# A change to a kernel

A Trainium2 kernel in raw Bass. Each change is traced through the code before it is run; then its result is given, and at the end why.

## The inputs

The reference program's inputs, by name, type and shape:

~~~text
L0_attn_x: float32 [16, 512, 128]
L0_attn_basis: float32 [128, 128]
L0_attn_q_coeffs: float32 [32, 128]
L0_attn_k_coeffs: float32 [32, 128]
L0_attn_v_coeffs: float32 [32, 128]
L0_attn_o_coeffs: float32 [32, 128]
L0_attn_decay_logit: float32 []
L0_attn_out_scale: float32 []
L0_ffn_router_w: float32 [128, 4]
L0_ffn_router_b: float32 [4]
L0_ffn_load_balancer: float32 [4]
L0_ffn_sw_w1: float32 [128, 512]
L0_ffn_sw_w3: float32 [128, 512]
L0_ffn_sw_w2: float32 [512, 128]
L0_ffn_me_eq_w: float32 [128, 128]
L0_ffn_me_eq_b: float32 [128]
L0_ffn_me_wv: float32 [128, 128]
L0_ffn_me_bv: float32 [128]
L0_ffn_me_wo: float32 [128, 128]
L0_ffn_me_bo: float32 [128]
L0_ffn_me_c1w: float32 [128, 256]
L0_ffn_me_c1b: float32 [256]
L0_ffn_me_c2w: float32 [256, 128]
L0_ffn_me_c2b: float32 [128]
L0_ffn_ce_syn_w: float32 [128, 128]
L0_ffn_ce_syn_b: float32 [128]
L0_ffn_ce_wv: float32 [128, 128]
L0_ffn_ce_bv: float32 [128]
L0_ffn_ce_wo: float32 [128, 128]
L0_ffn_ce_bo: float32 [128]
L0_ffn_ce_n1g: float32 [128]
L0_ffn_ce_n1b: float32 [128]
L0_ffn_ce_f1w: float32 [128, 256]
L0_ffn_ce_f1b: float32 [256]
L0_ffn_ce_f2w: float32 [256, 128]
L0_ffn_ce_f2b: float32 [128]
L0_ffn_ce_n2g: float32 [128]
L0_ffn_ce_n2b: float32 [128]
L0_ffn_ce_gen_w: float32 [128, 128]
L0_ffn_ce_gen_b: float32 [128]
L0_ffn_ml_w1: float32 [128, 512]
L0_ffn_ml_b1: float32 [512]
L0_ffn_ml_w2: float32 [512, 128]
L0_ffn_ml_b2: float32 [128]
~~~

## The kernel

This version passes the check below. Parts that the changes do not touch are left out, as marked.

~~~python
from contextlib import ExitStack
import concourse.bass as bass
from concourse import mybir
F32 = mybir.dt.float32
F32R = mybir.dt.float32r
I32 = mybir.dt.int32
ALU = mybir.AluOpType
ACT = mybir.ActivationFunctionType
AX = mybir.AxisListType
P = 128
GROUPS = 16
T = 512
NT = T // P
PAIRS = GROUPS // 2
C = 32
E = 4
# ... lines 17 to 19 left out
LOADS = [
    [("basisT", P), ("qkT", 4 * C), ("vcT", C), ("ocT", C), ("ce_x0", P + 1), ("ce_wv", P), ("ce_wo", P),
     ("router", E), ("gen_w", P)],
# ... lines 23 to 25 left out
    [("f2w", 2 * P), ("sw_w2", I), ("me_c2w", 2 * P), ("ml_w2", I)],
# ... lines 27 to 39 left out
ROWS = {"gen_b": (0, P), "router_b": (P, E), "balancer": (P + E, E), "decay_logit": (P + 2 * E, 1),
        "out_scale": (P + 2 * E + 1, 1), "me_c2b": (P + 2 * E + 2, P)}
RCOLS = 2 * (P + E + 1)
SPLIT, _at = {}, 0
for _name, _width in (("w1", I), ("w3", I), ("ml", I), ("f1", 2 * P), ("f2", 2 * P), ("sw2", I),
                      ("ml2", I), ("me", 2 * P), ("qk", 4 * C)):
# ... lines 46 to 48 left out
WEIGHT_SPLITS = [(SPLIT["w1"], "sw_w1", 2 * I), (SPLIT["ml"], "ml_w1", I + 2 * P), (SPLIT["f2"], "f2w", 2 * P),
                 (SPLIT["sw2"], "sw_w2", I), (SPLIT["ml2"], "ml_w2", I)]
FIRST_SPLITS = 2
EX_BANK = {3: 0, 0: 1, 2: 1, 1: 0}
TOKW = 2 * P + E
UNITS = ([f"tok{t}" for t in range(NT)] + ["a0", "b0", "c0", "c1", "c2", "c3"]
         + [f"sc{t}" for t in range(NT)] + ["a1", "b1", "f1_0", "f1_1", "a2", "b2", "a3", "b3", "f2", "m0", "m1", "ut"])
NU = len(UNITS)
BANKS = 4
assert 2 * NU % BANKS == 0
class Group:
    def __init__(self, pair, off):
        self.pair, self.off = pair, off
        self.par = off % 2
# ... lines 63 to 66 left out
    def count(self, per, n):
        return self.pair * (2 * per) + (self.off * per + n)
    def half(self, per, n):
# ... lines 70 to 72 left out
    def bank(self, unit):
        return (NU * self.off + UNITS.index(unit)) % BANKS
# ... lines 75 to 80 left out
        eng.wait_ge(sem, value)
def build(nc: bass.Bass, x: bass.AP, weights: bass.AP, vecs: bass.AP, rows: bass.AP, out: bass.AP):
    with ExitStack() as ctx:
        def sb(name, shape, dt=F32):
            return ctx.enter_context(nc.sbuf_tensor(name, shape, dt))
        def sem(name):
            return ctx.enter_context(nc.semaphore(name))
        W = sb("W", [P, WCOLS])
        VEC = sb("VEC", [P, len(VECS)])
# ... lines 90 to 103 stand in the diff
        mask = sb("mask", [P, T])
        scaled = sb("scaled", [P, I])
        table_pick = sb("table_pick", [P, 1])
        power = sb("power", [P, 9])
# ... lines 108 to 114 stand in the diff
        pl = sb("pl", [P, NT, P + E])
        n1 = sb("n1", [P, NT, P])
        Q = sb("Q", [3 * C, T], F32R)
        K = sb("K", [3 * C, T], F32R)
        th = sb("th", [P, NT, T])
        hid = {e: sb(f"hid{e}", [P, k, T]) for e, k in ((0, 4), (3, 4), (1, 2), (2, 2))}
        hidh, hidl = ({e: sb(f"{n}{e}", [P, k, T], F32R) for e, k in ((0, 4), (3, 4), (2, 2))}
                      for n in ("hidh", "hidl"))
        exT = sb("exT", [P, T])
        h2 = sb("h2", [P, T])
        h2h = sb("h2h", [P, T], F32R)
        h2l = sb("h2l", [P, T], F32R)
        u = sb("u", [P, T])
        stats = {k: sb(f"stats_{k}", [P, NT, 6]) for k in "xcu"}
        mv = {k: sb(f"mv_{k}", [P, NT, 2]) for k in "xcu"}
# ... lines 130 to 140 stand in the diff
        coef = [sb(f"coef{k}", [P, NT, E]) for k in range(2)]
        vT = sb("vT", [C, P])
        oT = sb("oT", [C, P])
        ce_x1, ce_x2, me_x1, me_x2 = (sb(name, [P, P + 1]) for name in ("ce_x1", "ce_x2", "me_x1", "me_x2"))
        gen_s = sb("gen_s", [P, P])
        bcast = sb("bcast", [P, 2, P])
        PW = 2 * P + 1
        with ExitStack() as lent:
            bit, expo, pacc, ptry = (lent.enter_context(nc.sbuf_tensor(name, shape, dt)) for name, shape, dt in (
                ("bit", [P, 7, PW], I32), ("expo", [P, PW], I32), ("pacc", [P, PW], F32), ("ptry", [P, PW], F32)))
        pr = sb("pr", [P, NT, T])
        e2 = sb("e2", [P, NT, P])
        sb("rest_of_powers", [P, 10 * PW - 5 * T + 4 * 8])
        gate = sb("gate", [P, 4, T])
        S = [ctx.enter_context(nc.psum_tensor(f"S{b}", [P, T], F32)) for b in range(BANKS)]
        TR = ctx.enter_context(nc.psum_tensor("TR", [P, T], F32))
        EX = [ctx.enter_context(nc.psum_tensor(f"EX{b}", [P, NT, P], F32)) for b in range(2)]
# ... lines 158 to 170 left out
        setup_act = sem("setup_act")
# ... lines 172 to 175 left out
        unit_ready = sem("unit_ready")
# ... lines 177 to 181 left out
        x_split = sem("x_split")
# ... lines 183 to 192 left out
        lean_ready = sem("lean_ready")
        tlean_ready = sem("tlean_ready")
        th_ready = sem("th_ready")
        att_ready = sem("att_ready")
        att_added = sem("att_added")
        hid_high = {e: sem(f"hid_high{e}") for e in (0, 2, 3)}
        hid_low = {e: sem(f"hid_low{e}") for e in (0, 2, 3)}
        ex_summed = sem("ex_summed")
        ex_copied = sem("ex_copied")
        u_stats = sem("u_stats")
# ... lines 203 to 210 stand in the diff
            return W[:, at + first:at + first + (full if width is None else width)]
        def vec(name):
            n = VECS.index(name)
            return VEC[:, n:n + 1]
        def row(name):
            at, width = ROWS[name]
            return ROW[:, at:at + width]
        ALL = [S[0], S[1], S[2], S[3], EX[0], EX[1], ATT]
        flat = [b[:, :] if len(b.shape) == 2 else b[:, :, :].rearrange("p t n -> p (t n)") for b in ALL]
        FIRST = ["ce1", "vT", "oT", "qk", "ce2", "vo", "ce", "ce_b"]
        MM = FIRST + ["me1", "gen", "me2", "gen_b", "me", "me_b"]
        TAKEN = [name for name in MM if name not in ("vT", "oT")]
        bank_of = [n % len(ALL) if n < len(FIRST) else ALL.index(EX[n % 2]) for n in range(len(MM))]
        def prod(name, rows_=P, cols=P):
            return flat[bank_of[MM.index(name)]][0:rows_, 0:cols]
# ... lines 226 to 236 left out
        def _(sp):
            def load_x(g):
                sp.dma_start(X[g.par][:, :, :], x[g.index()].rearrange("(t p) h -> p t h", p=P)) \
                    .then_inc(x_loaded[g.par], DMA_INC)
# ... lines 241 to 244 left out
            def store(g):
                sp.wait_ge(out_ready, g.count(1, 1))
                sp.dma_start(out[g.index()].rearrange("(t p) h -> p t h", p=P), OUT[g.par][:, :, :]) \
                    .then_inc(out_stored[g.par], DMA_INC)
            def turn(g, first, last):
                if not first:
                    store(g.prev())
                if two_more(g):
                    sp.wait_ge(att_added, g.count(1, 1))
# ... lines 254 to 258 left out
        def _(pool):
            steps = [0]
            def const(ins):
                steps[0] += 1
                ins.then_inc(pool_const, 1)
                pool.wait_ge(pool_const, steps[0])
            pool.iota(expo[:, 0:P], [[-1, P]], base=-1, channel_multiplier=1).then_inc(expo_ready, 1)
            pool.iota(expo[:, P:P + 1], [[0, 1]], base=0, channel_multiplier=1).then_inc(expo_ready, 1)
            pool.iota(expo[:, P + 1:PW], [[-1, P]], base=P - 1, channel_multiplier=0).then_inc(expo_ready, 1)
            const(pool.memset(nhalf[:, :], -0.5))
            const(pool.memset(minus1[:, :], -1.0))
            const(pool.memset(eps4[:, :], EPS))
            const(pool.memset(ident[:, :], 0.0))
# ... lines 272 to 280 stand in the diff
                return pool.tensor_tensor(rstd[k][:, :], veps[k][:, :], nhalf[:, :], ALU.pow)
            def norm(k, src, dst, done):
                root(k)
                pool.tensor_tensor(negmean[k][:, :], mv[k][:, :, 0], minus1[:, :], ALU.mult)
                pool.drain()
                for t in range(NT):
                    pool.tensor_scalar(dst[:, t, :], src[:, t, 0:P], negmean[k][:, t:t + 1], rstd[k][:, t:t + 1],
                                       ALU.add, ALU.mult).then_inc(done, 1)
            def norm_x(g):
                pool.wait_ge(x_stats, g.count(1, 1))
                norm("x", X[g.par], xn, x_normed)
            norm_x(Group(0, 0))
            def low_weights(splits):
                for n in splits:
                    first_col, name, width = WEIGHT_SPLITS[n]
                    pool.wait_ge(split_high, n + 1)
                    src = scaled[:, :] if name == "sw_w2" else w(name, 0, width)
# ... lines 298 to 303 stand in the diff
                    part = {3: {0: 1, 2: 2}, 0: {0: 1, 2: 2, 3: 3}}.get(e, {0: 1})[a]
                    pool.wait_ge(hid_high[e], g.count(parts, part))
                    for j in range(a, b):
                        pool.tensor_tensor(hidl[e][:, j, :], hid[e][:, j, :], hidh[e][:, j, :], ALU.subtract) \
                            .then_inc(hid_low[e], 1)
                pool.wait_ge(c_stats, g.count(1, 1))
                norm("c", pl, n1, c_normed)
                if not first:
                    root_u(g.prev())
                if first:
# ... lines 314 to 319 stand in the diff
                low(0, 2, 3)
                low(0, 3, 4)
                if two_more(g):
                    norm_x(Group(g.pair, g.off + 2))
            def root_u(g):
                pool.wait_ge(u_stats, g.count(1, 1))
                root("u").then_inc(u_rstd, 1)
            turns(pool, turn, root_u)
        @block.scalar
        def _(act):
            act.dma_start(ROW[:, :], rows[0:1, :].broadcast_to([P, RCOLS])).then_inc(row_loaded, DMA_INC)
            act.dma_start(VEC[:, :], vecs).then_inc(vec_loaded, DMA_INC)
            act.wait_ge(row_loaded, DMA_INC)
            act.activation(table_pick[:, :], row("decay_logit"), ACT.Gelu)
# ... lines 334 to 340 stand in the diff
                act.wait_ge(w_loaded[LOAD_OF[name]], DMA_INC)
                src = w(name, 0, width)
                if name == "sw_w2":
                    act.mul(scaled[:, :], src, 0.5).then_inc(half_done, 1)
                    act.wait_ge(half_done, 1)
                    src = scaled[:, :]
                act.copy(WH[:, first_col:first_col + width], src).then_inc(split_high, 1)
            act.wait_ge(setup_mm, MM.index("vT") + 1)
# ... lines 349 to 355 stand in the diff
            act.copy(bcast[:, 1, :], vec("n2b").broadcast_to([P, P])).then_inc(setup_act, 1)
            take_x(Group(0, 0))
            high_weights(1)
            def expert_copy(g, n, e, bias):
                act.wait_ge(ex_summed, g.count(2, n))
                src = EX[EX_BANK[e]][:, :, :].rearrange("p t n -> p (t n)")
                if bias is None:
                    ins = act.copy(exT[:, :], src)
                else:
                    ins = act.activation(exT[:, :], src, ACT.Identity, bias=vec(bias))
                ins.then_inc(ex_copied, 1)
            def turn(g, first, last):
                def unit(name):
                    act.wait_ge(unit_ready, g.count(NU, UNITS.index(name) + 1))
                    return S[g.bank(name)], released[g.bank(name)]
                for t in range(NT):
                    tok, _ = unit(f"tok{t}")
                    act.copy(z[:, t, :], tok[:, 0:P]).then_inc(z_taken, 1)
                def half_gate(j):
                    a, _ = unit(f"a{j}")
                    act.activation(th[:, j, :], a[:, :], ACT.Tanh, scale=0.5).then_inc(th_ready, 1)
                def high(e, a, b, unit_name):
                    act.wait_ge(released[g.bank(unit_name)], g.uses_before(unit_name) + 1)
                    act.copy(hidh[e][:, a:b, :], hid[e][:, a:b, :]).then_inc(hid_high[e], 1)
                act.wait_ge(qk_ready, g.count(1, 1))
                act.copy(Q[0:2 * C, :], qk_bank[0:2 * C, :])
                act.copy(Q[2 * C:3 * C, :], qk_bank[0:C, :]).then_inc(qk_high, 1)
                half_gate(0)
                act.copy(K[0:2 * C, :], qk_bank[2 * C:4 * C, :]).then_inc(qk_high, 1)
                for j in range(4):
                    c, free = unit(f"c{j}")
                    act.activation(hid[3][:, j, :], c[:, :], ACT.Gelu, bias=vec(f"ml_b1{j}")).then_inc(free, 1)
                    if first and j == 1:
                        for n in range(FIRST_SPLITS, len(WEIGHT_SPLITS)):
                            high_weights(n)
                act.wait_ge(c_turned, g.count(1, 1))
                act.activation(h2[:, :], TR[:, :], ACT.Identity, bias=vec("n1b"), scale=vec("n1g")) \
                    .then_inc(h2_ready, 1)
                act.wait_ge(h2_ready, g.count(1, 1))
# ... lines 395 to 408 stand in the diff
                expert_copy(g, 1, 3, "ml_b2")
                high(0, 3, 4, "b3")
                if not last:
                    take_x(g.next())
                expert_copy(g, 2, 0, None)
                for j in range(2):
                    m, free = unit(f"m{j}")
                    act.activation(hid[1][:, j, :], m[:, :], ACT.Gelu, bias=me_b[:, j:j + 1]).then_inc(free, 1)
            turns(act, turn, lambda g: None)
        @block.vector
        def _(dve):
            chain = [0]
            def link(ins):
                chain[0] += 1
                ins.then_inc(setup_dve, 1)
                dve.wait_ge(setup_dve, chain[0])
            def x_moments(g):
                dve.wait_ge(x_loaded[g.par], g.half(DMA_INC, DMA_INC))
                for t in range(NT):
                    dve.bn_stats(stats["x"][:, t, :], X[g.par][:, t, :])
                dve.drain()
# ... lines 430 to 438 left out
            def decay_steps(count):
                for _ in range(count):
# ... lines 441 to 443 left out
                    if kind == "power" and n == 0:
                        ins = dve.tensor_scalar(power[:, 0:1], power[:, 8:9], 0.5, 0.5, ALU.mult, ALU.add)
                    elif kind == "power":
                        ins = dve.tensor_tensor(power[:, n:n + 1], power[:, n - 1:n], power[:, n - 1:n], ALU.mult)
                    elif kind == "times":
                        ins = dve.tensor_scalar(ptry[:, :], pacc[:, :], power[:, n:n + 1], None, ALU.mult)
# ... lines 450 to 457 left out
            def product(name):
                assert TAKEN[taken[0]] == name
                dve.wait_ge(setup_mm, MM.index(name) + 1)
                taken[0] += 1
            def took(ins):
                ins.then_inc(setup_took, 1)
                dve.wait_ge(setup_took, taken[0])
            dve.wait_ge(vec_loaded, DMA_INC)
            dve.wait_ge(w_loaded[0], DMA_INC)
            link(dve.tensor_tensor(tokb[:, P:P + E], row("router_b"), row("balancer"), ALU.add))
            decay_steps(1)
            product("ce1")
            dve.tensor_scalar(ce_x1[:, P:P + 1], prod("ce1", cols=P + 1)[:, P:P + 1], vec("ce_bv"), None, ALU.add)
            took(dve.tensor_copy(ce_x1[:, 0:P], prod("ce1")))
            decay_steps(2)
            product("qk")
            qk = slice(SPLIT["qk"], SPLIT["qk"] + 4 * C)
            link(dve.tensor_copy(WH[:, qk], prod("qk", cols=4 * C)))
            took(dve.tensor_tensor(WL[:, qk], prod("qk", cols=4 * C), WH[:, qk], ALU.subtract))
            product("ce2")
            link(dve.tensor_tensor(ce_x2[:, :], prod("ce2", cols=P + 1), w("ce_x0"), ALU.add))
            took(dve.tensor_scalar(ce_x2[:, P:P + 1], ce_x2[:, P:P + 1], vec("ce_bo"), None, ALU.add))
# ... lines 480 to 489 stand in the diff
            decay_steps(1)
            def x_low(g):
                dve.wait_ge(x_high, g.count(1, 1))
                dve.tensor_tensor(xl[g.par][:, :], TR[:, :], xh[g.par][:, :], ALU.subtract).then_inc(x_split, 1)
            x_low(Group(0, 0))
            decay_steps(4)
            def fold_first():
                dve.wait_ge(w_loaded[LOAD_OF["me_x0"]], DMA_INC)
                product("me1")
                dve.tensor_scalar(me_x1[:, P:P + 1], prod("me1", cols=P + 1)[:, P:P + 1], vec("me_bv"), None, ALU.add)
# ... lines 500 to 505 stand in the diff
                took(dve.tensor_copy(me_x2[:, 0:P], prod("me2")))
                product("gen_b")
                took(dve.tensor_tensor(gen_bias[:, :], prod("gen_b"), row("gen_b"), ALU.add))
            def fold_last():
                me = slice(SPLIT["me"], SPLIT["me"] + 2 * P)
                product("me")
                link(dve.tensor_copy(WH[:, me], prod("me", cols=2 * P)))
                took(dve.tensor_tensor(WL[:, me], prod("me", cols=2 * P), WH[:, me], ALU.subtract))
                product("me_b")
                took(dve.tensor_tensor(me_b[:, :], prod("me_b", cols=2),
                                       VEC[:, VECS.index("me_c1b0"):VECS.index("me_c1b0") + 2], ALU.add))
            def finish_mask():
                decay_steps(len(DECAY_STEPS) - decay_at[0])
                dve.wait_ge(decay_step, len(DECAY_STEPS))
                dve.tensor_scalar(mask[:, 0:P], pacc[:, P + 1:PW], pacc[:, P:P + 1], power[:, 8:9],
                                  ALU.mult, ALU.mult)
                dve.tensor_scalar(mask[:, P:2 * P], pacc[:, P + 1:PW], pacc[:, P:P + 1], power[:, 7:8],
                                  ALU.mult, ALU.mult)
                dve.tensor_scalar(mask[:, 2 * P:3 * P], pacc[:, P + 1:PW], pacc[:, P:P + 1], None, ALU.mult)
                link(dve.tensor_scalar(ptry[:, 0:P], expo[:, 0:P], 0.0, None, ALU.is_ge))
                link(dve.tensor_tensor(mask[:, 3 * P:T], pacc[:, 0:P], ptry[:, 0:P], ALU.mult))
            def mix(g, n, e):
                dve.wait_ge(ex_ready, g.count(E, n))
                for t in range(NT):
                    ins = dve.scalar_tensor_tensor(out=OUT[g.par][:, t, :], in0=EX[EX_BANK[e]][:, t, :],
                                                   scalar=coef[g.par][:, t, e:e + 1], in1=OUT[g.par][:, t, :],
                                                   op0=ALU.mult, op1=ALU.add)
                ins.then_inc(ex_taken, 1)
            def expert2_scale(g):
                dve.wait_ge(u_rstd, g.count(1, 1))
                dve.wait_ge(ex_ready, g.count(E, 4))
                for t in range(NT):
                    ins = dve.scalar_tensor_tensor(out=e2[:, t, :], in0=EX[EX_BANK[2]][:, t, :],
                                                   scalar=rstd["u"][:, t:t + 1], in1=gen_bias[:, :],
                                                   op0=ALU.mult, op1=ALU.add)
                ins.then_inc(ex_taken, 1)
            def expert1(g):
                dve.wait_ge(ex_taken, g.count(E, 2))
                mix(g, 3, 1)
            def expert2_add(g):
                dve.wait_ge(ex_taken, g.count(E, 4))
                for t in range(NT):
                    ins = dve.scalar_tensor_tensor(out=OUT[g.par][:, t, :], in0=e2[:, t, :],
# ... lines 549 to 554 stand in the diff
                    ins = dve.bn_stats(stats["u"][:, t, :], S[g.bank("ut")][:, t * P:(t + 1) * P])
                ins.then_inc(released[g.bank("ut")], 1)
            def u_combine(g):
                dve.drain()
                for t in range(NT):
                    ins = dve.bn_aggr(mv["u"][:, t, :], stats["u"][:, t, :])
                ins.then_inc(u_stats, 1)
            def expert0(g):
                dve.wait_ge(ex_taken, g.count(E, 1))
                mix(g, 2, 0)
            def turn(g, first, last):
                def unit(name):
                    dve.wait_ge(unit_ready, g.count(NU, UNITS.index(name) + 1))
                    return S[g.bank(name)], released[g.bank(name)]
                if not first:
                    u_moments(g.prev())
                for t in range(NT):
                    dve.wait_ge(z_taken, g.count(NT, t + 1))
                    dve.tensor_tensor(pl[:, t, :], S[g.bank(f"tok{t}")][:, P:TOKW], tokb[:, :], ALU.add) \
                        .then_inc(released[g.bank(f"tok{t}")], 1)
                    if first:
                        decay_steps(2)
                for t in range(NT):
                    b = g.bank(f"tok{t}")
                    dve.wait_ge(released[b], g.uses_before(f"tok{t}") + 1)
                    dve.bn_stats(stats["c"][:, t, :], pl[:, t, 0:P])
                dve.drain()
# ... lines 582 to 587 stand in the diff
                        sc, free = unit(f"sc{s}")
                        dve.tensor_tensor(pr[:, s, 0:n], sc[:, 0:n], mask[:, T - n:T], ALU.mult).then_inc(free, 1)
                def silu(j):
                    dve.wait_ge(th_ready, g.count(4, j + 1))
                    a, a_free = S[g.bank(f"a{j}")], released[g.bank(f"a{j}")]
                    dve.scalar_tensor_tensor(out=gate[:, j, :], in0=th[:, j, :], scalar=1.0, in1=a[:, :],
                                             op0=ALU.add, op1=ALU.mult).then_inc(a_free, 1)
                    b, b_free = unit(f"b{j}")
                    dve.wait_ge(a_free, g.uses_before(f"a{j}") + 1)
                    dve.tensor_tensor(hid[0][:, j, :], gate[:, j, :], b[:, :], ALU.mult).then_inc(b_free, 1)
                dve.wait_ge(qk_high, g.count(2, 1))
                dve.tensor_tensor(Q[C:2 * C, :], qk_bank[C:2 * C, :], Q[C:2 * C, :], ALU.subtract)
                silu(0)
                dve.wait_ge(qk_high, g.count(2, 2))
                dve.tensor_tensor(K[2 * C:3 * C, :], qk_bank[3 * C:4 * C, :], K[C:2 * C, :], ALU.subtract) \
# ... lines 603 to 605 left out
                    finish_mask()
                masked_scores()
                if first:
                    fold_first()
                if not first:
                    expert0(g.prev())
                    u_combine(g.prev())
                dve.wait_ge(h2_high, g.count(1, 1))
                dve.tensor_tensor(h2l[:, :], h2[:, :], h2h[:, :], ALU.subtract).then_inc(h2_low, 1)
# ... lines 615 to 640 stand in the diff
                wait(dve, out_stored[g.par], g.half(DMA_INC, 0))
                dve.wait_ge(att_ready, g.count(1, 1))
                dve.tensor_tensor(OUT[g.par][:, :, :], ATT[:, :, :], X[g.par][:, :, :], ALU.add) \
                    .then_inc(att_added, 1)
# ... lines 645 to 669 stand in the diff
            def tail(g):
                u_moments(g)
                u_combine(g)
                expert0(g)
                expert1(g)
                expert2_scale(g)
                expert2_add(g)
            turns(dve, turn, tail)
        @block.tensor
        def _(pe):
            done = [0]
            def setup(name, n_out, lhsT, rhs, rows_=P):
                assert MM[done[0]] == name
                before = [n for n in range(done[0]) if bank_of[n] == bank_of[done[0]]]
                if before:
                    after(MM[before[-1]])
                pe.matmul(prod(name, rows_, n_out), lhsT, rhs, start=True, stop=True).then_inc(setup_mm, 1)
                done[0] += 1
# ... lines 688 to 691 left out
            setup("vT", P, w("vcT"), w("basisT"), C)
            setup("oT", P, w("ocT"), w("basisT"), C)
            setup("qk", 4 * C, w("basisT"), w("qkT"))
            after("ce1")
            setup("ce2", P + 1, w("ce_wo"), ce_x1[:, :])
            pe.wait_ge(setup_act, 2)
            setup("vo", P, vT[:, :], oT[:, :])
            def turn_x(g):
                for t in range(NT):
                    pe.wait_ge(x_normed, g.count(NT, t + 1))
                    ins = pe.transpose(TR[:, t * P:(t + 1) * P], xn[:, t, :], ident[:, :])
                ins.then_inc(x_turned, 1)
            pe.wait_ge(pool_const, POOL_CONSTS)
            turn_x(Group(0, 0))
            after("ce2")
            setup("ce", P, ce_x2[:, 0:P], ident[:, :])
            pe.wait_ge(setup_dve, CE_BIAS_LINK)
            setup("ce_b", P, bcast[:, 0, :], ident[:, :])
            def fold_first():
                pe.wait_ge(w_loaded[LOAD_OF["me_x0"]], DMA_INC)
                setup("me1", P + 1, w("me_wv"), w("me_x0"))
                pe.wait_ge(setup_act, ACT_SETUP)
                setup("gen", P, center[:, :], gen_s[:, :])
            def fold_second():
                after("me1")
# ... lines 717 to 722 stand in the diff
                for j in range(2):
                    ins = pe.matmul(flat[bank_of[MM.index("me_b")]][:, j:j + 1], w("me_c1w", j * P, P),
                                    me_x2[:, P:P + 1], start=True, stop=True)
                ins.then_inc(setup_mm, 1)
            pe.wait_ge(setup_act, 3)
            after("ce_b")
            def expert_sum(g, e, parts, col):
                bank = EX[EX_BANK[e]][:, :, :].rearrange("p t n -> p (t n)")
                for j in range(parts):
                    pe.wait_ge(hid_low[e], g.count(parts, j + 1))
                    wh, wl = WH[:, col + j * P:col + (j + 1) * P], WL[:, col + j * P:col + (j + 1) * P]
                    pe.matmul(bank, wh, hidh[e][:, j, :], start=(j == 0), stop=False)
                    pe.matmul(bank, wh, hidl[e][:, j, :], start=False, stop=False)
                    ins = pe.matmul(bank, wl, hidh[e][:, j, :], start=False, stop=(j == parts - 1))
# ... lines 737 to 748 stand in the diff
                for t in range(NT):
                    ins = pe.matmul(EX[EX_BANK[2]][:, t, :], u[:, t * P:(t + 1) * P], gen_c[:, :],
                                    start=True, stop=True)
                ins.then_inc(ex_ready, 1)
            def expert_turn(g, n, e):
                pe.wait_ge(ex_copied, g.count(2, n))
                for t in range(NT):
                    ins = pe.transpose(EX[EX_BANK[e]][:, t, :], exT[:, t * P:(t + 1) * P], ident[:, :])
                ins.then_inc(ex_ready, 1)
            def turn(g, first, last):
                def fill(name):
                    wait(pe, released[g.bank(name)], g.uses_before(name))
                    return S[g.bank(name)]
                def three(name, col, hi, lo):
                    bank = fill(name)
                    wh, wl = WH[:, col:col + P], WL[:, col:col + P]
# ... lines 765 to 778 stand in the diff
                pe.matmul(qk_bank, wl, h, start=False, stop=True).then_inc(qk_ready, 1)
                def gates(j):
                    three(f"a{j}", SPLIT["w1"] + j * P, h, l)
                    three(f"b{j}", SPLIT["w3"] + j * P, h, l)
                if first:
                    fold_first()
                    pe.wait_ge(split_low, 1)
                gates(0)
                if first:
                    pe.wait_ge(split_low, 2)
                for j in range(4):
                    if j == 2 and not first:
                        expert_turn(g.prev(), 2, 0)
                    three(f"c{j}", SPLIT["ml"] + j * P, h, l)
                pe.wait_ge(qk_split, g.count(1, 1))
# ... lines 794 to 799 stand in the diff
                    bank = fill(f"sc{s}")
                    pe.matmul(bank[:, 0:(s + 1) * P], K[:, s * P:(s + 1) * P], Q[:, 0:(s + 1) * P],
                              start=True, stop=True).then_inc(unit_ready, 1)
                gates(1)
                if first:
                    fold_second()
                else:
                    expert1(g.prev())
                    expert2(g.prev())
# ... lines 809 to 811 left out
                b = g.bank(f"sc{NT - 1}")
# ... lines 813 to 825 left out
                else:
                    pe.wait_ge(ex_taken, g.prev().count(E, 3))
                expert_sum(g, 3, 4, SPLIT["ml2"])
                bank = fill("f2")
                for j in range(2):
                    pe.wait_ge(hid_low[2], g.count(2, j + 1))
                    wh, wl = (m[:, SPLIT["f2"] + j * P:SPLIT["f2"] + (j + 1) * P] for m in (WH, WL))
                    pe.matmul(bank[:, :], wh, hidh[2][:, j, :], start=(j == 0), stop=False)
                    pe.matmul(bank[:, :], wh, hidl[2][:, j, :], start=False, stop=False)
                    ins = pe.matmul(bank[:, :], wl, hidh[2][:, j, :], start=False, stop=(j == 1))
                ins.then_inc(unit_ready, 1)
# ... lines 837 to 840 left out
                if not first:
                    pe.wait_ge(ex_taken, g.prev().count(E, 4))
                expert_sum(g, 0, 4, SPLIT["sw2"])
                three("m0", SPLIT["me"], h, l)
                three("m1", SPLIT["me"] + P, h, l)
                b = g.bank("f2")
                pe.wait_ge(released[b], g.uses_before("f2") + 1)
                bank = fill("ut")
                for t in range(NT):
                    ins = pe.transpose(bank[:, t * P:(t + 1) * P], u[:, t * P:(t + 1) * P], ident[:, :])
                ins.then_inc(unit_ready, 1)
            def tail(g):
                expert_turn(g, 2, 0)
# ... lines 854 to 863 stand in the diff
    import numpy as np
    import concourse.bacc as bacc
    from concourse.bass_utils import run_bass_kernel_spmd
    a = {k[7:] if k.startswith("L0_ffn_") else k: np.asarray(v) for k, v in inputs.items()}
    def chunks(m):
        return np.concatenate([m[j * P:(j + 1) * P] for j in range(m.shape[0] // P)], axis=1)
    basis_t = a["L0_attn_basis"].T
    q, k = a["L0_attn_q_coeffs"].T, a["L0_attn_k_coeffs"].T
    packed = {
        "basisT": basis_t, "qkT": np.concatenate([q, q, k, k], axis=1),
        "vcT": a["L0_attn_v_coeffs"].T, "ocT": a["L0_attn_o_coeffs"].T,
        "ce_x0": np.concatenate([a["ce_syn_w"].T, a["ce_syn_b"][:, None]], axis=1),
        "ce_wv": a["ce_wv"], "ce_wo": a["ce_wo"], "router": a["router_w"], "gen_w": a["ce_gen_w"],
        "sw_w1": a["sw_w1"], "sw_w3": a["sw_w3"],
        "me_x0": np.concatenate([a["me_eq_w"].T, a["me_eq_b"][:, None]], axis=1),
        "me_wv": a["me_wv"], "me_wo": a["me_wo"], "me_c1w": a["me_c1w"],
        "ml_w1": a["ml_w1"], "f1w": a["ce_f1w"],
        "f2w": chunks(a["ce_f2w"]), "sw_w2": chunks(a["sw_w2"]), "me_c2w": chunks(a["me_c2w"]),
# ... lines 882 to 890 left out
    row = np.concatenate([a["ce_gen_b"], a["router_b"], a["load_balancer"],
                          a["L0_attn_decay_logit"].reshape(1), a["L0_attn_out_scale"].reshape(1),
                          a["me_c2b"]])
    arrays = {
# ... lines 895 to 897 left out
        "rows": np.ascontiguousarray(row[None, :]),
# ... lines 899 to 902 left out
    out = nc.dram_tensor("out", (GROUPS, T, P), F32, kind="ExternalOutput").ap()
# ... lines 904 to 906 left out
~~~

## The check

Each version is built for the chip and then run in the instruction-level simulator with its race detector on. The run must end, and the outputs must be finite and agree with the reference within bounds. A version can fail by a data race, a semaphore race, a deadlock, NaN or inf, wrong values, a read of memory that it has not written, or a refusal by the build. The simulator fills memory that was never written with NaN and refuses most reads of bytes that still belong to an earlier tile.

## Change 1, to the kernel above

~~~diff
--- before.py
+++ after.py
@@ -90,14 +90,18 @@
         ROW = sb("ROW", [P, RCOLS])
         WH = sb("WH", [P, SCOLS], F32R)
         WL = sb("WL", [P, SCOLS], F32R)
-        tokw = sb("tokw", [P, TOKW])
+        TH = sb("TH", [P, TOKW], F32R)
+        TL = sb("TL", [P, TOKW], F32R)
         tokb = sb("tokb", [P, P + E])
         ident = sb("ident", [P, P])
         center = sb("center", [P, P])
         me_b = sb("me_b", [P, 2])
         gen_c = sb("gen_c", [P, P])
         gen_bias = sb("gen_bias", [P, P])
-        earlier = sb("earlier", [P, E, E])
+        tlean1 = sb("tlean1", [P, NT, E])
+        ones = sb("ones", [P, P], F32R)
+        c2b_high = sb("c2b_high", [P, P], F32R)
+        c2b_rows = sb("c2b_rows", [P, T], F32R)
         minus1 = sb("minus1", [P, NT])
         eps4 = sb("eps4", [P, NT])
         nhalf = sb("nhalf", [P, NT])
@@ -108,7 +112,6 @@
         X = [sb(f"X{k}", [P, NT, P]) for k in range(2)]
         OUT = [sb(f"OUT{k}", [P, NT, P]) for k in range(2)]
         xn = sb("xn", [P, NT, P])
-        xT = [sb(f"xT{k}", [P, T]) for k in range(2)]
         xh = [sb(f"xh{k}", [P, T], F32R) for k in range(2)]
         xl = [sb(f"xl{k}", [P, T], F32R) for k in range(2)]
         z = sb("z", [P, NT, P])
@@ -130,11 +133,6 @@
         negmean = {k: sb(f"negmean_{k}", [P, NT]) for k in "xc"}
         veps = {k: sb(f"veps_{k}", [P, NT]) for k in "xcu"}
         rstd = {k: sb(f"rstd_{k}", [P, NT]) for k in "xcu"}
-        more = sb("more", [P, NT, E, E])
-        same = sb("same", [P, NT, E, E])
-        rank = sb("rank", [P, NT, E])
-        top = sb("top", [P, NT, E])
-        topsum = sb("topsum", [P, NT])
         lean = sb("lean", [P, NT, E])
         tlean = sb("tlean", [P, NT, E])
         half = sb("half", [P, NT, E])
@@ -203,8 +201,9 @@
         u_rstd = sem("u_rstd")
         ex_ready = sem("ex_ready")
         ex_taken = sem("ex_taken")
-        bias1_added = sem("bias1_added")
+        coef_ready = sem("coef_ready")
         route_step = sem("route_step")
+        c2b_ready = sem("c2b_ready")
         out_ready = sem("out_ready")
         def w(name, first=0, width=None):
             at, full = COL[name]
@@ -272,9 +271,8 @@
             const(pool.affine_select(out=ident[:, :], in_=ident[:, :], compare_op=ALU.not_equal, fill=1.0, base=0,
                                      pattern=[[-1, P]], channel_multiplier=1))
             const(pool.tensor_scalar(center[:, :], ident[:, :], 1.0, -1.0 / P, ALU.mult, ALU.add))
-            const(pool.memset(earlier[:, :, :], 0.0))
-            for e in range(1, E):
-                const(pool.memset(earlier[:, e, 0:e], 1.0))
+            const(pool.memset(ones[:, :].bitcast(F32), 1.0))
+            const(pool.memset(c2b_rows[:, :].bitcast(F32), 0.0))
             def root(k):
                 pool.tensor_tensor(veps[k][:, :], mv[k][:, :, 1], eps4[:, :], ALU.add)
                 pool.drain()
@@ -298,6 +296,12 @@
                     cols = slice(first_col, first_col + width)
                     pool.tensor_tensor(WL[:, cols], src, WH[:, cols], ALU.subtract).then_inc(split_low, 1)
             low_weights(range(FIRST_SPLITS))
+            def weigh(g):
+                pool.wait_ge(tlean_ready, g.count(1, 1))
+                pool.tensor_scalar(tlean1[:, :, :], tlean[:, :, :], 1.0, None, ALU.add)
+                pool.drain()
+                pool.tensor_tensor(coef[g.par][:, :, :], tlean1[:, :, :], half[:, :, :], ALU.mult) \
+                    .then_inc(coef_ready, 1)
             def turn(g, first, last):
                 def low(e, a, b):
                     parts = {3: 2, 2: 1, 0: 3}[e]
@@ -314,6 +318,7 @@
                     low_weights(range(FIRST_SPLITS, len(WEIGHT_SPLITS)))
                     norm_x(g.next())
                 low(3, 0, 2)
+                weigh(g)
                 low(3, 2, 4)
                 low(2, 0, 2)
                 low(0, 0, 2)
@@ -334,7 +339,6 @@
             act.activation(power[:, 8:9], row("decay_logit"), ACT.Tanh, scale=0.5).then_inc(decay_tanh, 1)
             def take_x(g):
                 act.wait_ge(x_turned, g.count(1, 1))
-                act.copy(xT[g.par][:, :], TR[:, :])
                 act.copy(xh[g.par][:, :], TR[:, :]).then_inc(x_high, 1)
             def high_weights(n):
                 first_col, name, width = WEIGHT_SPLITS[n]
@@ -349,7 +353,7 @@
             act.copy(vT[:, :], prod("vT", C)).then_inc(setup_act, 1)
             act.wait_ge(setup_mm, MM.index("oT") + 1)
             act.mul(oT[:, :], prod("oT", C), row("out_scale")[0:C]).then_inc(setup_act, 1)
-            act.copy(tokw[:, 2 * P:TOKW], w("router")).then_inc(setup_act, 1)
+            act.copy(TH[:, 2 * P:TOKW], w("router")).then_inc(setup_act, 1)
             high_weights(0)
             act.wait_ge(vec_loaded, DMA_INC)
             act.mul(gen_s[:, :], w("gen_w"), vec("n2g")).then_inc(setup_act, 1)
@@ -395,14 +399,14 @@
                 act.copy(h2h[:, :], h2[:, :]).then_inc(h2_high, 1)
                 half_gate(1)
                 high(3, 0, 2, "c1")
+                act.wait_ge(lean_ready, g.count(1, 1))
+                act.activation(tlean[:, :, :], lean[:, :, :], ACT.Tanh).then_inc(tlean_ready, 1)
                 high(3, 2, 4, "c3")
                 for j in range(2):
                     f, free = unit(f"f1_{j}")
                     act.activation(hid[2][:, j, :], f[:, :], ACT.Relu, bias=vec(f"f1b{j}")).then_inc(free, 1)
                 high(2, 0, 2, "f1_1")
                 high(0, 0, 2, "b1")
-                act.wait_ge(lean_ready, g.count(1, 1))
-                act.activation(tlean[:, :, :], lean[:, :, :], ACT.Tanh).then_inc(tlean_ready, 1)
                 half_gate(2)
                 half_gate(3)
                 high(0, 2, 3, "b2")
@@ -480,10 +484,14 @@
             link(dve.tensor_copy(bcast[:, 0, :], ce_x2[:, P:P + 1].broadcast_to([P, P])))
             assert chain[0] == CE_BIAS_LINK
             product("vo")
-            took(dve.tensor_copy(tokw[:, 0:P], prod("vo")))
+            link(dve.tensor_copy(TH[:, 0:P], prod("vo")))
+            took(dve.tensor_tensor(TL[:, 0:P], prod("vo"), TH[:, 0:P], ALU.subtract))
             decay_steps(2)
             product("ce")
-            took(dve.tensor_copy(tokw[:, P:2 * P], prod("ce")))
+            link(dve.tensor_copy(TH[:, P:2 * P], prod("ce")))
+            took(dve.tensor_tensor(TL[:, P:2 * P], prod("ce"), TH[:, P:2 * P], ALU.subtract))
+            dve.wait_ge(setup_act, 3)
+            dve.tensor_tensor(TL[:, 2 * P:TOKW], w("router"), TH[:, 2 * P:TOKW], ALU.subtract)
             decay_steps(1)
             product("ce_b")
             took(dve.tensor_copy(tokb[:, 0:P], prod("ce_b")))
@@ -500,6 +508,16 @@
                 took(dve.tensor_copy(me_x1[:, 0:P], prod("me1")))
                 product("gen")
                 took(dve.tensor_copy(gen_c[:, :], prod("gen")))
+            def bias_rows():
+                link(dve.tensor_copy(c2b_high[:, :], row("me_c2b")))
+                for at, what in ((0, "high"), (C, "low")):
+                    dst = c2b_rows[at:at + 1, :].rearrange("p (t n) -> p t n", t=NT)
+                    high = c2b_high[at:at + 1, :].unsqueeze(1).broadcast_to([1, NT, P])
+                    full = row("me_c2b")[at:at + 1, :].unsqueeze(1).broadcast_to([1, NT, P])
+                    if what == "high":
+                        dve.tensor_copy(dst, high)
+                    else:
+                        dve.tensor_tensor(dst, full, high, ALU.subtract).then_inc(c2b_ready, 1)
             def fold_second():
                 product("me2")
                 dve.tensor_scalar(me_x2[:, P:P + 1], prod("me2", cols=P + 1)[:, P:P + 1], vec("me_bo"), None, ALU.add)
@@ -549,6 +567,37 @@
                                                    scalar=coef[g.par][:, t, 2:3], in1=OUT[g.par][:, t, :],
                                                    op0=ALU.mult, op1=ALU.add)
                 ins.then_inc(out_ready, 1)
+            def route(g):
+                at, spot = 0, {}
+                for name, width in (("logit", E), ("beats", E * E), ("rank", E), ("top", E), ("topsum", 1)):
+                    spot[name] = TR[:, at:at + NT * width].rearrange("p (t e) -> p t e", t=NT)
+                    at += NT * width
+                logit, beats, rank, top, topsum = spot.values()
+                grid = beats.rearrange("p t (e f) -> p t e f", e=E)
+                done = [0]
+                def step(ins):
+                    done[0] += 1
+                    ins.then_inc(route_step, 1)
+                    dve.wait_ge(route_step, g.count(ROUTE_STEPS, done[0]))
+                def across(mine, other):
+                    return (logit[:, :, other].unsqueeze(2).broadcast_to([P, NT, 2, 2]),
+                            logit[:, :, mine].unsqueeze(3).broadcast_to([P, NT, 2, 2]))
+                lower, upper = slice(0, 2), slice(2, 4)
+                even, odd = logit[:, :, 0:3:2], logit[:, :, 1:4:2]
+                step(dve.tensor_copy(logit, pl[:, :, P:P + E]))
+                dve.memset(beats[:, :, 0:E * E:E + 1], 0.0)
+                dve.tensor_tensor(grid[:, :, lower, upper], *across(lower, upper), ALU.is_gt)
+                dve.tensor_tensor(grid[:, :, upper, lower], *across(upper, lower), ALU.is_ge)
+                dve.tensor_tensor(beats[:, :, 1:12:10], odd, even, ALU.is_gt)
+                step(dve.tensor_tensor(beats[:, :, 4:15:10], even, odd, ALU.is_ge))
+                step(dve.tensor_reduce(rank, grid, AX.X, ALU.add))
+                dve.tensor_scalar(half[:, :, :], rank, 1.5, 0.5, ALU.is_lt, ALU.mult)
+                step(dve.scalar_tensor_tensor(out=top, in0=rank, scalar=1.5, in1=logit,
+                                              op0=ALU.is_lt, op1=ALU.mult))
+                step(dve.tensor_reduce(topsum[:, :, 0], top, AX.X, ALU.add))
+                assert done[0] == ROUTE_STEPS
+                dve.scalar_tensor_tensor(out=lean[:, :, :], in0=topsum.broadcast_to([P, NT, E]), scalar=-0.5,
+                                         in1=logit, op0=ALU.mult, op1=ALU.add).then_inc(lean_ready, 1)
             def u_moments(g):
                 dve.wait_ge(unit_ready, g.count(NU, NU))
                 for t in range(NT):
@@ -582,6 +631,7 @@
                 for t in range(NT):
                     ins = dve.bn_aggr(mv["c"][:, t, :], stats["c"][:, t, :])
                 ins.then_inc(c_stats, 1)
+                route(g)
                 def masked_scores():
                     for s in range(NT):
                         n = (s + 1) * P
@@ -615,26 +665,7 @@
                 silu(1)
                 if first:
                     fold_second()
-                rs = [0]
-                def route(ins):
-                    rs[0] += 1
-                    ins.then_inc(route_step, 1)
-                    dve.wait_ge(route_step, g.count(ROUTE_STEPS, rs[0]))
-                logit = pl[:, :, P:P + E]
-                mine = logit.unsqueeze(3).broadcast_to([P, NT, E, E])
-                other = logit.unsqueeze(2).broadcast_to([P, NT, E, E])
-                route(dve.tensor_tensor(same[:, :, :, :], other, mine, ALU.is_equal))
-                route(dve.tensor_tensor(same[:, :, :, :], same[:, :, :, :],
-                                        earlier[:, :, :].unsqueeze(1).broadcast_to([P, NT, E, E]), ALU.mult))
-                route(dve.tensor_tensor(more[:, :, :, :], other, mine, ALU.is_gt))
-                route(dve.tensor_tensor(more[:, :, :, :], more[:, :, :, :], same[:, :, :, :], ALU.add))
-                route(dve.tensor_reduce(rank[:, :, :], more[:, :, :, :], AX.X, ALU.add))
-                route(dve.scalar_tensor_tensor(out=top[:, :, :], in0=rank[:, :, :], scalar=1.5, in1=logit,
-                                               op0=ALU.is_lt, op1=ALU.mult))
-                route(dve.tensor_reduce(topsum[:, :], top[:, :, :], AX.X, ALU.add))
-                dve.scalar_tensor_tensor(out=lean[:, :, :], in0=topsum[:, :].unsqueeze(2).broadcast_to([P, NT, E]),
-                                         scalar=-0.5, in1=logit, op0=ALU.mult, op1=ALU.add).then_inc(lean_ready, 1)
-                route(dve.tensor_scalar(half[:, :, :], rank[:, :, :], 1.5, 0.5, ALU.is_lt, ALU.mult))
+                    bias_rows()
                 if not first:
                     expert1(g.prev())
                     expert2_scale(g.prev())
@@ -645,25 +676,16 @@
                 if first:
                     fold_last()
                 silu(2)
-                dve.wait_ge(tlean_ready, g.count(1, 1))
-                route(dve.scalar_tensor_tensor(out=coef[g.par][:, :, :], in0=tlean[:, :, :], scalar=1.0,
-                                               in1=half[:, :, :], op0=ALU.add, op1=ALU.mult))
-                assert rs[0] == ROUTE_STEPS
                 silu(3)
                 if not first:
                     expert2_add(g.prev())
                 f2, free = unit("f2")
                 dve.scalar_tensor_tensor(out=u[:, :], in0=f2[:, :], scalar=vec("f2b"), in1=h2[:, :],
                                          op0=ALU.add, op1=ALU.add).then_inc(free, 1)
-                dve.wait_ge(att_added, g.count(1, 1))
-                for t in range(NT):
-                    ins = dve.scalar_tensor_tensor(out=OUT[g.par][:, t, :], in0=row("me_c2b"),
-                                                   scalar=coef[g.par][:, t, 1:2], in1=OUT[g.par][:, t, :],
-                                                   op0=ALU.mult, op1=ALU.add)
-                ins.then_inc(bias1_added, 1)
                 if not last:
                     x_low(g.next())
-                dve.wait_ge(bias1_added, g.count(1, 1))
+                dve.wait_ge(att_added, g.count(1, 1))
+                dve.wait_ge(coef_ready, g.count(1, 1))
                 mix(g, 1, 3)
                 if two_more(g):
                     x_moments(Group(g.pair, g.off + 2))
@@ -717,6 +739,7 @@
                 setup("me2", P + 1, w("me_wo"), me_x1[:, :])
                 setup("gen_b", P, bcast[:, 1, :], w("gen_w"))
             def fold_last():
+                pe.wait_ge(c2b_ready, 1)
                 after("me2")
                 setup("me", 2 * P, me_x2[:, 0:P], w("me_c1w"))
                 after("gen_b")
@@ -737,12 +760,14 @@
                 ins.then_inc(ex_summed, 1)
             def expert1(g):
                 pe.wait_ge(ex_taken, g.count(E, 1))
+                pe.matmul(EX[EX_BANK[1]][:, :, :].rearrange("p t n -> p (t n)"), ones[:, :], c2b_rows[:, :],
+                          start=True, stop=False)
                 b = g.bank("m1")
                 pe.wait_ge(released[b], g.uses_before("m1") + 1)
                 for t in range(NT):
                     for j in range(2):
                         ins = pe.matmul(EX[EX_BANK[1]][:, t, :], hid[1][:, j, t * P:(t + 1) * P],
-                                        w("me_c2w", j * P, P), start=(j == 0), stop=(j == 1))
+                                        w("me_c2w", j * P, P), start=False, stop=(t == NT - 1 and j == 1))
                 ins.then_inc(ex_ready, 1)
             def expert2(g):
                 pe.wait_ge(ex_taken, g.count(E, 2))
@@ -765,14 +790,17 @@
                     pe.matmul(bank[:, :], wh, hi, start=True, stop=False)
                     pe.matmul(bank[:, :], wh, lo, start=False, stop=False)
                     pe.matmul(bank[:, :], wl, hi, start=False, stop=True).then_inc(unit_ready, 1)
-                h, l, full = xh[g.par][:, :], xl[g.par][:, :], xT[g.par]
+                h, l = xh[g.par][:, :], xl[g.par][:, :]
                 pe.wait_ge(x_high, g.count(1, 1))
                 for t in range(NT):
                     bank = fill(f"tok{t}")
-                    pe.matmul(bank[:, 0:TOKW], full[:, t * P:(t + 1) * P], tokw[:, :], start=True, stop=True) \
-                        .then_inc(unit_ready, 1)
+                    pe.matmul(bank[:, 0:TOKW], h[:, t * P:(t + 1) * P], TH[:, :], start=True, stop=False)
+                    pe.matmul(bank[:, 0:TOKW], h[:, t * P:(t + 1) * P], TL[:, :], start=False, stop=False)
+                pe.wait_ge(x_split, g.count(1, 1))
+                for t in range(NT):
+                    pe.matmul(S[g.bank(f"tok{t}")][:, 0:TOKW], l[:, t * P:(t + 1) * P], TH[:, :],
+                              start=False, stop=True).then_inc(unit_ready, 1)
                 wait(pe, att_added, g.count(1, 0))
-                pe.wait_ge(x_split, g.count(1, 1))
                 wh, wl = (m[:, SPLIT["qk"]:SPLIT["qk"] + 4 * C] for m in (WH, WL))
                 pe.matmul(qk_bank, wh, h, start=True, stop=False)
                 pe.matmul(qk_bank, wh, l, start=False, stop=False)
@@ -794,6 +822,8 @@
                 for s in range(NT):
                     if s == NT - 1:
                         for t in range(NT):
+                            if t == 0:
+                                pe.wait_ge(lean_ready, g.count(1, 1))
                             pe.wait_ge(c_normed, g.count(NT, t + 1))
                             ins = pe.transpose(TR[:, t * P:(t + 1) * P], n1[:, t, :], ident[:, :])
                         ins.then_inc(c_turned, 1)
@@ -854,10 +884,10 @@
                 expert1(g)
                 expert2(g)
             turns(pe, turn, tail)
-ROUTE_STEPS = 9
+ROUTE_STEPS = 5
 DECAY_STEPS = ([("power", 0), ("power", 1), ("times", 0), ("power", 2), ("take", 0)]
                + [s for n in range(1, 7) for s in (("power", n + 2), ("times", n), ("take", n))])
-POOL_CONSTS = 10
+POOL_CONSTS = 8
 CE_BIAS_LINK = 4
 ACT_SETUP = 5
 def kernel(**inputs):
~~~

### Trace

1. Hunks in order.
 - Buffers: `tokw` becomes `TH`, `TL` (F32R). `earlier`, `xT`, `more`, `same`, `rank`, `top` and `topsum` go. `tlean1`, `ones`, `c2b_high` and `c2b_rows` come.
 - Semaphores: `bias1_added` goes; `coef_ready` and `c2b_ready` come.
 - Pool: two bitcast memsets replace four of `earlier`; `weigh(g)` is added between two `low(3, ...)` calls.
 - ACT: the `xT` copy goes, the router copy targets `TH`, and the tanh of `lean` moves earlier.
 - DVE setup: `TH`/`TL` splits and `bias_rows`.
 - DVE turn: `route(g)` moves to just after `c_stats`, with its scratch in PSUM tensor `TR`; the bias loop goes and a `coef_ready` wait comes.
 - PE: `fold_last` waits `c2b_ready`; `expert1` begins with a bias matmul; tok matmuls become three passes; transposes into `TR` wait `lean_ready`.
 - Constants: `ROUTE_STEPS` 5, `POOL_CONSTS` 8.

2. Space. Removed: 4096 (`xT`) + 64 + 656 (routing scratch) + 1040 (`tokw`) bytes per partition. Added: 2080 + 64 + 512 + 512 + 2048. The balance is 5856 removed against 5216 added, so SBUF use shrinks by 640 bytes.

3. Pool constants. `nhalf`, `minus1`, `eps4`, ident memset, ident select, `center`, `ones`, `c2b_rows` make 8, equal to `POOL_CONSTS`.

4. Does `CE_BIAS_LINK` = 4 still hold? Links are `tokb` 1, `qk` 2, `ce2` 3, `bcast` 4; the new links for `TH` come after the assert. It holds.

5. `TH` and `TL`. `TH[:, 0:P]` is linked, then `TL[:, 0:P]` reads it after the wait, and `took` releases the product bank only after both PSUM reads. The router columns of `TH` are ACT's third `setup_act`; DVE waits 3 before subtracting. The `TL` router write has no increment, but the `ce_b` copy behind it on DVE's strict FIFO increments `setup_took`, and PE runs `after("ce_b")`. All 260 columns of both are written before the first tok matmul.

6. Tok units. NU is 26. For off 0 the banks of tok0..3 are 0,1,2,3; for off 1 they are 2,3,0,1. Four distinct banks stay open, each started once and stopped in the second loop. At off 1, `fill("tok3")` needs bank 1, last used by the previous `ut` (25 % 4 = 1), released by `u_moments` at DVE's turn start. That needs only `unit_ready`. `x_split` for the group came in the turn before. No cycle appears.

7. Is `TR` free when `route(g)` writes it? ACT's read ends with `x_high`, which `x_low(g)` awaits; DVE's own read is `x_low(g)`, whose `x_split` PE awaits before the tok matmuls that raise `unit_ready`; ACT awaits that before `z_taken`, and DVE awaits `z_taken` before `route(g)`. The next PE write is the transpose of `n1`, behind `pe.wait_ge(lean_ready, g.count(1, 1))`, and `lean` is the last `TR` access of `route`. `turn_x(next)` has its exact place in lines left out; as it must follow the `n1` transposes, it is behind the same wait. Bank overlap is closed by that line.

8. Does the comparison grid cover all 16 cells? Diagonal 0,5,10,15; lower/upper 2,3,6,7; upper/lower 8,9,12,13; `1:12:10` gives 1,11; `4:15:10` gives 4,14. All are covered once. Cell (e=0, f=1) is logit1 > logit0 and cell (1, 0) is logit0 >= logit1, so ties favour the earlier expert as before. Scratch is 16+64+16+16+4 = 116 columns. Steps are copy, beats, rank, top, topsum: 5, equal to `ROUTE_STEPS`.

9. Are those operands legal? `logit`, `rank`, `top`, `topsum` are all slices of `TR`, hence PSUM. `across` returns two views of `logit`, so `dve.tensor_tensor(grid[:, :, lower, upper], *across(lower, upper), ALU.is_gt)` has two PSUM tensor inputs. So have `upper, lower`, both `odd`/`even` compares, the `top` instruction (`in0=rank`, `in1=logit`) and the `lean` instruction (`in0=topsum`, `in1=logit`). The Trainium skill's PSUM page says a VectorE instruction may take at most one tensor input from PSUM, and that with two the chip reads the second as zeros with no error. Neither operand is a pointer scalar, and none of these is an exempt pair. The printed older instructions pair PSUM with SBUF, for example `in0=th[:, j, :]`, `in1=a[:, :]`. This breaks an operand rule in six instructions.

10. What would follow if the build let it through with zeros? The `is_gt` between `lower` and `upper` would test `other > 0`, `top` would become 0, and `lean` would lose the logit. Coefficients would be visibly wrong. Should the tools not model the rule, the arithmetic is right.

11. `weigh`. `tlean_ready` orders `tlean` directly and `half` through `lean_ready`. For reuse, DVE waits `coef_ready` for g-1 before `mix(g-1, 1, 3)`, which precedes `route(g)`; thus `lean`, `half` and, through ACT, `tlean` are free. `coef[g.par]` was last read in `expert2_add(g-2)`, inside turn g-1. A `drain` stands between the two Pool operations, which use SBUF only.

12. Early tanh. ACT waits `lean_ready` after `high(3, 0, 2)`, and `route` on DVE depends only on tok results. Pool reaches `weigh` after `low(3, 0, 2)`, already fed. No cycle.

13. `expert1`. `c2b_rows` is zero except partitions 0 (high) and 32 (low), so ones times it gives the full bias in each row. `start=True` covers all 512 columns of one bank and later `start=False` matmuls add. The `c2b_rows` memset precedes DVE's rows through PE's `pool_const` wait, `x_turned` and `x_high`. `c2b_ready` comes before PE's `fold_last`, and DVE reaches `bias_rows` needing only `fold_second`. The memsets use an F32 bitcast of F32R tensors; the Trainium skill does not say whether that is accepted.

14. Weighing. Order, counts, reuse and space close. The standing fault is the two-PSUM-input VectorE instructions in `route`, present on every schedule and in the first group. A refusal of the operands comes before any run, so it is ranked first; wrong routing values come next if the build lets them pass. The forecast is a refused build, with some chance that the rule is unchecked and the version passes.

Verdict before the run: the build refuses it (chance of passing: 35 in 100).

### Result

The version was refused by the build.

~~~text
AssertionError: tensor_tensor: in0 and in1 cannot both be in PSUM; an instruction reads at most one non-scalar input from PSUM (copy one to SBUF first)
  line 699, in _: turns(dve, turn, tail)
  line 227, in turns: turn(Group(0, 0), True, False)
  line 634, in turn: route(g)
  line 589, in route: dve.tensor_tensor(grid[:, :, lower, upper], *across(lower, upper), ALU.is_gt)
~~~

## Trying a fix

Step 9 found this fault. The refused `tensor_tensor` takes both `in0` and `in1` from `logit`, which change 1 placed in `TR`. Keeping `logit` in SBUF, as a view of `pl`, mends all six instructions; `rank` and `topsum` may stay in PSUM.

~~~diff
--- before.py
+++ after.py
@@ -570,8 +570,9 @@
             def route(g):
                 at, spot = 0, {}
-                for name, width in (("logit", E), ("beats", E * E), ("rank", E), ("top", E), ("topsum", 1)):
+                for name, width in (("beats", E * E), ("rank", E), ("top", E), ("topsum", 1)):
                     spot[name] = TR[:, at:at + NT * width].rearrange("p (t e) -> p t e", t=NT)
                     at += NT * width
-                logit, beats, rank, top, topsum = spot.values()
+                beats, rank, top, topsum = spot.values()
+                logit = pl[:, :, P:P + E]
                 grid = beats.rearrange("p t (e f) -> p t e f", e=E)
                 done = [0]
@@ -585,5 +586,4 @@
                 lower, upper = slice(0, 2), slice(2, 4)
                 even, odd = logit[:, :, 0:3:2], logit[:, :, 1:4:2]
-                step(dve.tensor_copy(logit, pl[:, :, P:P + E]))
                 dve.memset(beats[:, :, 0:E * E:E + 1], 0.0)
                 dve.tensor_tensor(grid[:, :, lower, upper], *across(lower, upper), ALU.is_gt)
@@ -885,5 +885,5 @@
                 expert2(g)
             turns(pe, turn, tail)
-ROUTE_STEPS = 5
+ROUTE_STEPS = 4
 DECAY_STEPS = ([("power", 0), ("power", 1), ("times", 0), ("power", 2), ("take", 0)]
                + [s for n in range(1, 7) for s in (("power", n + 2), ("times", n), ("take", n))])
~~~

The four comparisons read only SBUF; `top` and `lean` pair one PSUM input with SBUF `logit`. The removed copy leaves beats, rank, top and topsum, so `ROUTE_STEPS` is 4. DVE has already waited on the `released` counts of all `pl` writes, and no buffer is added. The chief risk is a fault the refusal hid, such as the bitcast memsets of F32R tensors or the bias matmul; ordering and counts otherwise close. Chance of passing: 84 in 100.

The patched version passed the check.

The pass confirms that the operand rule is met throughout `route` and that four steps match `ROUTE_STEPS`; the patched version was not run on a chip. The patch cures the fault and adds no order. It gives up only the PSUM copy of `logit`, so 100 columns of `TR` serve as scratch instead of 116. The forecast's risks, the bitcast memsets and the bias matmul, did not fail, though no run tested either alone.

## Why change 1 failed

The deciding rule is that a VectorE instruction takes at most one tensor input from PSUM; the Trainium skill's PSUM page states it, and the builder asserts it. The removed block was protected because it read its logits from `pl` and kept all its scratch in SBUF. The build refused the failing version, so no program exists.

The trace in hindsight. The forecast of a refused build was right. Step 9 decided it, and its count of six illegal instructions holds when redone. Recounted and in agreement: the 640 byte balance, 8 Pool constants, 26 units, 116 scratch columns, 16 grid cells and, before the patch, 5 steps. The message settles the doubt of steps 10 and 14 over whether the tools model the operand rule. The patched version settles for the tools the `.bitcast(F32)` memsets that step 13 left open. Step 7 rested partly on the left-out place of `turn_x`. No second fault showed.

To carry over. When VectorE scratch moves from SBUF into PSUM, list the memory of both tensor inputs of every instruction that reads it, helper-built views included, and allow at most one in PSUM.
